# A change to a kernel

A Trainium2 kernel in raw Bass. Each change is traced through the code before it is run; then its result is given, and at the end why.

## The inputs

From the reference program:

~~~python
kernel_name = 'mk_adaln_attn_ffn_d1_seqx_r8_e46ab3'
~~~

The reference program's inputs, by name, type and shape:

~~~text
x: float32 [32, 32, 512]
itok_B_0_15: int32 [32]
L0_cond_weights: float32 [16, 32, 32]
L0_attn_wq: float32 [512, 4096]
L0_attn_wk: float32 [512, 1024]
L0_attn_wv: float32 [512, 1024]
L0_attn_wo: float32 [4096, 512]
L0_cond2_weights: float32 [16, 32, 32]
L0_ffn_qweight: float32 [512, 512]
L0_ffn_weight_scale: float32 []
L0_ffn_bias: float32 [512]
~~~

## The kernel

This version passes the check below. Parts that the changes do not touch are left out, as marked.

~~~python
from contextlib import ExitStack
import numpy as np
import concourse.bass as bass
from concourse import mybir
F32 = mybir.dt.float32
F32R = mybir.dt.float32r
BF16 = mybir.dt.bfloat16
I32 = mybir.dt.int32
ALU = mybir.AluOpType
ACT = mybir.ActivationFunctionType
AX_X = mybir.AxisListType.X
P = 128
BATCH, T, HID = 32, 32, 512
HEADS, KV, HD = 32, 8, 128
CONDS = 16
REP = HEADS // KV
ROWS = BATCH * T
TILES = ROWS // P
BPT = P // T
KC = HID // P
HALF = ROWS // 2
TPU = TILES // 2
BPU = HALF // T
ITEMS = 1 + REP
SCALE = 1.0 / float(np.sqrt(HD))
MASKED = -1.0e30
FP8_MAX = 448.0
SHIFT = float(2 ** 20)
KEPT, BY_PE = 4, (2, 4, 6)
BY_DVE = (0, 1, 3, 5, 7)
DIVIDED = (2, 1, 4, 3, 6, 5, 7)
CLIPPED = (0, 2, 1, 4, 3, 6, 5, 7)
STORE_ORDER = (0, 1, 3, 2, 4, 5, 6, 7)
LEAST = 1.5 * 2.0 ** 14
C_SVAL, C_CSEL, C_BLOCK, C_COS, C_SIN, C_IDENT, C_TRI = 0, 4, 36, 40, 72, 104, 232
C_FIRST = C_COS
C_WIDTH = C_TRI + T
V_LATE = 7
V_SLOTS = 6
V_BEFORE = (9, 11, 15, 16)
BIAS_ROWS = 33
SOFT_STEPS = 7
PRODUCTS = 7
SUMS = 7
SUM_PRODUCT = (2, 3, 4, 5, 5, 6, 7)
ITEM_SUM = (3, 5, 6, 7)
# ... lines 47 to 68 left out
def build(nc, x, itok, conds, wq, wk, wv, wo, qweight, w_scale, bias, consts, v_mem, out):
    with ExitStack() as ctx:
        def sb(name, shape, dt=F32, area=ctx):
            return area.enter_context(nc.sbuf_tensor(name, shape, dt))
        def sem(name):
            return ctx.enter_context(nc.semaphore(name))
# ... lines 75 to 84 left out
        with ExitStack() as products:
            hT_hi = sb("hT_hi", [P, KC, ROWS], F32R, products)
            hT_lo = sb("hT_lo", [P, KC, ROWS], F32R, products)
            t_hi = sb("t_hi", [P, 4, 2, HALF], F32R, products)
            t_lo = sb("t_lo", [P, 4, 2, HALF], F32R, products)
            with ExitStack() as opening:
                h_full = sb("h_full", [P, KC, ROWS], F32, opening)
                t_full = sb("t_full", [P, 4, 2, HALF], F32, opening)
                selectors = sb("selectors", [P, TILES // 2, 4, 2 * BPT, T], BF16, opening)
                wrest = sb("wrest", [P, 4, 2 * T], F32, opening)
                wpart = [sb(f"wpart{i}", [P, 4, 2 * T], BF16, opening) for i in range(3)]
                unused = sb("unused", [P, 1408], F32, opening)
                wbd1 = sb("wbd1", [P, TILES, BPT, T], F32, opening)
# ... lines 98 to 109 left out
                o_hi = sb("o_hi", [P, TPU, REP * P], F32R, steady)
# ... lines 111 to 117 left out
                wq_hi = sb("wq_hi", [P, PRODUCTS, 2, HD], F32R, steady)
                wq_lo = sb("wq_lo", [P, PRODUCTS, 2, HD], F32R, steady)
                wk_lo = sb("wk_lo", [P, KC, HD], F32R, steady)
                wo_hi = sb("wo_hi", [P, REP, HID], F32R, steady)
                wo_lo = sb("wo_lo", [P, REP, HID], F32R, steady)
                v_more = [sb(f"v_more{i}", [P, 512], F32, steady) for i in range(2)]
                raw_q = sb("raw_q", [P, 2, KC, 2 * HD], F32, steady)
                raw_k = sb("raw_k", [P, KC, HD], F32, steady)
                raw_o = sb("raw_o", [P, REP, HID], F32, steady)
        w8 = sb("w8", [P, KC, HID], BF16)
        wT = sb("wT", [P, KC, HID], BF16)
        y8 = sb("y8", [P, TILES, HID], BF16)
        raw_w8 = sb("raw_w8", [P, KC, HID])
        y_kept = sb("y_kept", [P, TPU, HID])
        y_divs = sb("y_divs", [P, TILES, HID])
        o2_hi = sb("o2_hi", [P, TPU, REP * P], F32R)
        o2_lo = sb("o2_lo", [P, TPU, REP * P], F32R)
        wo7_hi = sb("wo7_hi", [P, REP, HID], F32R)
        wo7_lo = sb("wo7_lo", [P, REP, HID], F32R)
        bank = [ctx.enter_context(nc.psum_tensor(f"bank{i}", [P, 512], F32)) for i in range(8)]
        a_ps, b_ps, c_ps, d_ps, e_ps, spare_ps = bank[0:6]
        k_ps, one_ps = a_ps, bank[6]
        product_ps = [one_ps, b_ps, c_ps, d_ps, b_ps, c_ps, e_ps]
        item_ps = [k_ps, d_ps, b_ps, c_ps, e_ps]
        o_ps = [c_ps, d_ps, spare_ps, e_ps]
        o2_ps = [b_ps, c_ps, d_ps, e_ps]
        s_ps = [spare_ps, a_ps]
        w_ps = bank[6:8]
        h_ps = bank[0:3]
        sel_ps = [bank[3], bank[4], bank[5], bank[7]]
        v_ps = bank[6:8]
        y_ps = [spare_ps, a_ps, spare_ps, a_ps, b_ps, c_ps, d_ps, e_ps]
        wT_ps = [spare_ps, a_ps]
        f_ps = [spare_ps, a_ps, bank[6], bank[7], b_ps, c_ps, d_ps, e_ps]
        dma_const, dma_cond, dma_cond_w, dma_ffn = (sem(n) for n in ("dma_const", "dma_cond", "dma_cond_w", "dma_ffn"))
        dma_x = [sem(f"dma_x{i}") for i in range(TILES // 2)]
        dma_wv = [sem(f"dma_wv{i}") for i in range(2)]
        dma_v = [sem(f"dma_v{i}") for i in range(V_SLOTS)]
        dma_vst = [sem(f"dma_vst{i}") for i in range(2)]
        dma_q = [sem(f"dma_q{i}") for i in range(2)]
        dma_k, dma_o, dma_out = sem("dma_k"), sem("dma_o"), sem("dma_out")
        const_done, ones_zeroed, warm_done = sem("const_done"), sem("ones_zeroed"), sem("warm_done")
        tok_step, sel_lhs, sel_mm, wbd_done, wbd2_done = (sem(n) for n in ("tok_step", "sel_lhs", "sel_mm", "wbd_done", "wbd2_done"))
        wpart_done, wrest_done = sem("wpart_done"), sem("wrest_done")
        h_mm, h_lo_done, h_kept = sem("h_mm"), sem("h_lo_done"), sem("h_kept")
        t_full_done, t_hi_done, t_lo_done = sem("t_full_done"), sem("t_hi_done"), sem("t_lo_done")
        wv_hi_done, wv_lo_done, v_mm, v_copied = sem("wv_hi_done"), sem("wv_lo_done"), sem("v_mm"), sem("v_copied")
        w_summed, wq_hi_done, wq_lo_done, wk_hi_done, wk_lo_done = (
            sem(n) for n in ("w_summed", "wq_hi_done", "wq_lo_done", "wk_hi_done", "wk_lo_done"))
        wo_hi_done, wo_lo_done = sem("wo_hi_done"), sem("wo_lo_done")
        prod_mm, key_mm, first_kept, sum_done = sem("prod_mm"), sem("key_mm"), sem("first_kept"), sem("sum_done")
        swap_done, rope_cos, rope_mul, rope_done = sem("swap_done"), sem("rope_cos"), sem("rope_mul"), sem("rope_done")
        scores_mm, s_turned, soft_step, exp_done = sem("scores_mm"), sem("s_turned"), sem("soft_step"), sem("exp_done")
        pv_mm, o_hi_done, o_lo_done, wo_mm, acc_done = (sem(n) for n in ("pv_mm", "o_hi_done", "o_lo_done", "wo_mm", "acc_done"))
        w8_scaled, w8_step, wT_mm, wT_done = sem("w8_scaled"), sem("w8_step"), sem("wT_mm"), sem("wT_done")
        pe_sum, act_result, ident_scaled = sem("pe_sum"), sem("act_result"), sem("ident_scaled")
        y_mm, y_copied, y_amax, tail_mm, tail_vec = (sem(n) for n in ("y_mm", "y_copied", "y_amax", "tail_mm", "tail_vec"))
        y_div_done, y_exp_done, y8_sum, y8_done = (
            sem(n) for n in ("y_div_done", "y_exp_done", "y8_sum", "y8_done"))
        bias_step, bias_done, bias_hi_done = (sem(n) for n in ("bias_step", "bias_done", "bias_hi_done"))
        f_mm, f_amax, f_kept, f_step, f_div_done, f_clip, result = (
            sem(n) for n in ("f_mm", "f_amax", "f_kept", "f_step", "f_div_done", "f_clip", "result"))
        x_rows = x.rearrange("(j b) c h -> j (b c) h", b=BPT)
        out_rows = out.rearrange("(j b) c h -> j (b c) h", b=BPT)
        wq_v = wq.rearrange("(c p) n -> p c n", p=P)
        wk_v = wk.rearrange("(c p) n -> p c n", p=P)
        wv_v = wv.rearrange("(c p) n -> p c n", p=P)
        wo_v = wo.rearrange("(h p) n -> p h n", p=P)
        qw_v = qweight.rearrange("(c p) n -> p c n", p=P)
        cond_v = conds.rearrange("(k p) n -> p k n", p=P)
        v_rows = v_mem.rearrange("t p n -> p t n")
        cos_b = cst[:, C_COS:C_COS + T].unsqueeze(1).broadcast_to([P, BPU, T])
        sin_b = cst[:, C_SIN:C_SIN + T].unsqueeze(1).broadcast_to([P, BPU, T])
# ... lines 191 to 197 left out
        by_batch = lambda a, b: a[:].rearrange("p j (h c t) -> p j h c t", h=REP, c=BPT)[:, :, :, b, :]
        half_rows = [slice(r * HALF, (r + 1) * HALF) for r in range(2)]
        wv_raw = [raw_o[:], raw_q[:].rearrange("p s c n -> p (s c n)").rearrange("p (c n) -> p c n", n=HID)]
        wv_hi, wv_lo = [wo_hi, o_hi], [wo_lo, o_lo]
        v_slot = [flat(s_exp), flat(p_tr), v_more[0][:], v_more[1][:], v_st[0][:].rearrange("p j n -> p (j n)"),
                  v_st[1][:].rearrange("p j n -> p (j n)")]
        right = [(hT_hi[:, 0:2, half_rows[0]], hT_lo[:, 0:2, half_rows[0]]), (t_hi[:, 1], t_lo[:, 1]), (t_hi[:, 2], t_lo[:, 2]),
                 (hT_hi[:, 2:4, half_rows[0]], hT_lo[:, 2:4, half_rows[0]]), (t_hi[:, 0], t_lo[:, 0]), (t_hi[:, 3], t_lo[:, 3]),
                 (hT_hi[:, 2:4, half_rows[1]], hT_lo[:, 2:4, half_rows[1]])]
        item_row = [0, 1, 0, 1]
        item_head = [0, 1, 1, 0]
        bias_row = raw_k[0:BIAS_ROWS].rearrange("p c n -> p (c n)")
        bias_sc = k_rot[0:BIAS_ROWS, 0, :]
        bias_parts = wk_hi[0:BIAS_ROWS].rearrange("p c n -> p (c n)")
        y_div = lambda t: y_divs[:, t, :]
        f_div = lambda t: wv_raw[1][:, t, :] if t < TPU else raw_o[:, t - TPU, :]
        y_exp = lambda t: f_div(t).bitcast(BF16)[:, 0:HID]
        f_keep = lambda t: y_kept[:, t, :]
        scaled_ident = first_p[:, 0:P]
        y_t = lambda t: y_kept[:, t, :] if t < TPU else y_ps[t][:]
        y_sum = [flat(p_tr), flat(s_nat[0])]
        tmp_scaled = [u[:].bitcast(BF16)[:, 0:HID] for u in (second_u, third_u)]
        tmp_sum = first_p[:]
        def left_part(h, i):
            a11, a12 = raw_q[:, h, 0:2, 0:HD], raw_q[:, h, 2:4, 0:HD]
            a22 = raw_q[:, h, 2:4, HD:2 * HD]
            return (a11, w_sum[:, 1], w_sum[:, 2], a12, w_sum[:, 0], a22, w_sum[:, 3])[i]
        def item_out(h, k):
            return k_rot[:, h, :] if k == 0 else q_rot[:, item_row[k - 1], 2 * h + item_head[k - 1], :]
        def unit_of(g, h):
            return (g - 2, 1) if h == 0 else (g - 1, 0)
        late = [range(V_BEFORE[n], V_BEFORE[n + 1]) for n in range(3)]
        block = ctx.enter_context(nc.Block())
        @block.sync
        def _(sp):
            sp.dma_start(tok_i[:], itok.unsqueeze(0).broadcast_to([P, BATCH])).then_inc(dma_cond, 16)
            sp.dma_start(cst[:, 0:C_FIRST], consts[:, 0:C_FIRST]).then_inc(dma_cond, 16)
            sp.dma_start(wcond[:], cond_v).then_inc(dma_cond_w, 16)
            for t in range(0, TILES, 2):
                sp.dma_start(xacc[:, t:t + 2, :], x_rows[t:t + 2].rearrange("t p h -> p t h")).then_inc(dma_x[t // 2], 16)
                if t == 2:
                    sp.dma_start(wv_raw[0], wv_v[:, :, 0:512]).then_inc(dma_wv[0], 16)
            sp.dma_start(cst[:, C_FIRST:C_WIDTH], consts[:, C_FIRST:C_WIDTH]).then_inc(dma_const, 16)
            sp.dma_start(wsc[:], w_scale.broadcast_to([P, 1])).then_inc(dma_const, 16)
            sp.wait_ge(dma_wv[0], 16)
            sp.dma_start(wv_raw[1], wv_v[:, :, 512:1024]).then_inc(dma_wv[1], 16)
            sp.dma_start(raw_k[:], wk_v[:, :, 0:HD]).then_inc(dma_k, 16)
            def store_values(i):
                n, t = divmod(i, TILES)
                sp.wait_ge(v_copied, i + 1)
                sp.dma_start(v_mem[t, :, n * 512:(n + 1) * 512], v_slot[i % V_SLOTS]).then_inc(dma_v[i % V_SLOTS], 16)
            def load_pair(g, h):
                sp.dma_start(raw_q[:, h], wq_v[:, :, bass.ds((2 * g + h) * 2 * HD, 2 * HD)]).then_inc(dma_q[h], 16)
            def load_values(g, r):
                sp.dma_start(v_st[r][:], v_rows[:, r * TPU:(r + 1) * TPU, bass.ds(g * HD, HD)]).then_inc(dma_vst[r], 16)
            store_values(0)
            store_values(1)
            sp.wait_ge(wv_lo_done, 2 * KC)
            load_pair(0, 0)
            store_values(2)
            store_values(3)
            load_pair(0, 1)
            store_values(4)
            store_values(5)
            sp.dma_start(raw_o[:], wo_v[:, 0:REP, :]).then_inc(dma_o, 16)
            for i in range(6, V_BEFORE[0]):
                store_values(i)
            def half(g, h, last):
                n = 2 * g + h
                if not (isinstance(g, int) and g == KV - 1):
                    sp.wait_ge(wq_lo_done, PRODUCTS * (n + 1))
                    load_pair(g + 1, h)
                    if h == 0:
                        sp.wait_ge(wk_lo_done, g + 1)
                        sp.dma_start(raw_k[:], wk_v[:, :, bass.ds((g + 1) * HD, HD)]).then_inc(dma_k, 16)
                if h == 0 and not (isinstance(g, int) and g < 2):
                    sp.wait_ge(wo_lo_done, (g - 1) * REP)
                    sp.dma_start(raw_o[:], wo_v[:, bass.ds((g - 1) * REP, REP), :]).then_inc(dma_o, 16)
                if not (isinstance(g, int) and n < 2):
                    if not (isinstance(g, int) and n < 4):
                        sp.wait_ge(pv_mm, BPT * (n - 3))
                    load_values(g - 1, h)
# ... lines 280 to 312 left out
                sp.dma_start(out_rows[t], xacc[:, t, :]).then_inc(dma_out, 16)
            sp.wait_ge(dma_out, 16 * TILES)
        @block.gpsimd
        def _(pool):
            def sum_weights(g, h):
                n = 2 * g + h
                pool.wait_ge(dma_q[h], 16 * (g + 1))
                if isinstance(g, int) and n == 0:
                    pool.wait_ge(sel_mm, TILES // 2)
                else:
                    pool.wait_ge(wq_lo_done, PRODUCTS * n)
                a11, a12 = raw_q[:, h, 0:2, 0:HD], raw_q[:, h, 2:4, 0:HD]
                a21, a22 = raw_q[:, h, 0:2, HD:2 * HD], raw_q[:, h, 2:4, HD:2 * HD]
                pool.tensor_tensor(w_sum[:, 0], a21, a22, ALU.add).then_inc(w_summed, 1)
                pool.tensor_tensor(w_sum[:, 2], a11, a21, ALU.subtract).then_inc(w_summed, 1)
                pool.wait_ge(w_summed, 4 * n + 1)
                pool.tensor_tensor(w_sum[:, 1], w_sum[:, 0], a11, ALU.subtract).then_inc(w_summed, 1)
                pool.wait_ge(w_summed, 4 * n + 3)
                pool.tensor_tensor(w_sum[:, 3], a12, w_sum[:, 1], ALU.subtract).then_inc(w_summed, 1)
            def q_low(g, h, i):
                n = PRODUCTS * (2 * g + h) + i
                pool.wait_ge(wq_hi_done, n + 1)
                pool.tensor_tensor(wq_lo[:, i], left_part(h, i), wq_hi[:, i].bitcast(F32), ALU.subtract).then_inc(wq_lo_done, 1)
            def k_low(g):
                pool.wait_ge(wk_hi_done, g + 1)
                pool.tensor_tensor(wk_lo[:], raw_k[:], wk_hi[:].bitcast(F32), ALU.subtract).then_inc(wk_lo_done, 1)
            def wo_low(g, h, lo):
                pool.wait_ge(wo_hi_done, g * REP + h + 1)
                hi = wo7_hi if lo is wo7_lo else wo_hi
                pool.tensor_tensor(lo[:, h, :], raw_o[:, h, :], hi[:, h, :].bitcast(F32), ALU.subtract).then_inc(wo_lo_done, 1)
            def rope_add(g, h, k):
                n = 5 * (2 * g + h) + k
                pool.wait_ge(rope_mul, n + 1)
                pool.tensor_tensor(item_out(h, k), item_out(h, k), q_swap[(h + k) % 2][:], ALU.add).then_inc(rope_done, 1)
            pool.wait_ge(wpart_done, 1)
            pool.tensor_tensor(wrest[:], wcond[:], wpart[0][:], ALU.subtract).then_inc(wrest_done, 1)
            pool.wait_ge(wpart_done, 2)
            pool.tensor_tensor(wpart[2][:], wrest[:], wpart[1][:], ALU.subtract).then_inc(wpart_done, 1)
            for c in range(KC):
                pool.wait_ge(wv_hi_done, c + 1)
                pool.tensor_tensor(wo_lo[:, c, :], raw_o[:, c, :], wo_hi[:, c, :].bitcast(F32), ALU.subtract).then_inc(wv_lo_done, 1)
            for c in range(KC):
                pool.wait_ge(wv_hi_done, KC + c + 1)
                pool.tensor_tensor(o_lo[:, c, :], wv_raw[1][:, c, :], o_hi[:, c, :].bitcast(F32), ALU.subtract).then_inc(wv_lo_done, 1)
            sum_weights(0, 0)
            for i in range(PRODUCTS):
                q_low(0, 0, i)
            k_low(0)
            def half(g, h, split_wo=None, split_all=None):
                follow = (g, 1) if h == 0 else (g + 1, 0)
                more = not (isinstance(g, int) and g == KV - 1 and h == 1)
                if more:
                    sum_weights(*follow)
                if split_all is not None:
                    for head in range(REP):
                        wo_low(split_all, head, wo_lo)
                if split_wo is not None:
                    wo_low(split_wo, 0, wo_lo)
                    wo_low(split_wo, 1, wo_lo)
                rope_add(g, h, 0)
                if split_wo is not None:
                    wo_low(split_wo, 2, wo_lo)
                    wo_low(split_wo, 3, wo_lo)
                if more:
                    for i in range(4):
                        q_low(*follow, i)
                for k in range(1, 5):
                    rope_add(g, h, k)
                if more:
                    if h == 1:
                        k_low(g + 1)
                    for i in range(4, PRODUCTS):
                        q_low(*follow, i)
            half(0, 0)
            half(0, 1)
            half(1, 0, split_all=0)
            half(1, 1)
            with pool.Fori(2, KV - 1) as g:
                half(g, 0)
                half(g, 1, split_wo=g - 1)
            half(KV - 1, 0)
            half(KV - 1, 1, split_wo=KV - 2)
            for head in range(REP):
                wo_low(KV - 1, head, wo7_lo)
        @block.scalar
        def _(act):
            def h_high(t):
                act.wait_ge(h_mm, t + 1)
                act.activation(hT_hi[:, :, t * P:(t + 1) * P], h_ps[t % 3][:].rearrange("p (c r) -> p c r", c=KC), ACT.Copy)
            def h_keep(t):
                act.activation(h_full[:, :, t * P:(t + 1) * P], h_ps[t % 3][:].rearrange("p (c r) -> p c r", c=KC),
                               ACT.Copy).then_inc(h_kept, 1)
            def wv_high(c):
                n = c // KC
                act.wait_ge(dma_wv[n], 16)
                act.activation(wv_hi[n][:, c % KC, :], wv_raw[n][:, c % KC, :], ACT.Copy).then_inc(wv_hi_done, 1)
            def t_high(i):
                act.wait_ge(t_full_done, i + 1)
                slot = (0, 2, 1, 3)[i]
                act.activation(t_hi[:, slot], t_full[:, slot], ACT.Copy).then_inc(t_hi_done, 1)
            act.wait_ge(dma_cond_w, 16)
            act.activation(wpart[0][:], wcond[:], ACT.Copy).then_inc(wpart_done, 1)
            act.wait_ge(wrest_done, 1)
            act.activation(wpart[1][:], wrest[:], ACT.Copy).then_inc(wpart_done, 1)
            wv_high(0)
            for t in range(2):
                h_high(t)
                h_keep(t)
            wv_high(1)
            wv_high(2)
            wv_high(3)
            for t in range(2, 4):
                h_high(t)
                h_keep(t)
            for c in range(KC, 2 * KC):
                wv_high(c)
            for t in range(4, 6):
                h_high(t)
                h_keep(t)
            def q_high(g, h, i):
                n = 2 * g + h
                if i in (0, 3, 5):
                    act.wait_ge(dma_q[h], 16 * (g + 1))
                else:
                    act.wait_ge(w_summed, 4 * n + (0, 3, 2, 0, 1, 0, 4)[i])
                if not (isinstance(g, int) and n == 0):
                    act.wait_ge(prod_mm, PRODUCTS * (n - 1) + i + 1)
                act.activation(wq_hi[:, i], left_part(h, i), ACT.Copy).then_inc(wq_hi_done, 1)
            def k_high(g):
                act.wait_ge(dma_k, 16 * (g + 1))
                if not (isinstance(g, int) and g == 0):
                    act.wait_ge(key_mm, 2 * g)
                act.activation(wk_hi[:], raw_k[:], ACT.Copy).then_inc(wk_hi_done, 1)
            def wo_high(g, hi, heads=range(REP)):
                act.wait_ge(dma_o, 16 * (g + 1))
                if isinstance(g, int) and g == 0:
                    act.wait_ge(v_mm, TILES)
                elif hi is wo7_hi:
                    act.wait_ge(scores_mm, 2 * KV)
                else:
                    act.wait_ge(wo_mm, 2 * TPU * g)
                for head in heads:
                    act.activation(hi[:, head, :], raw_o[:, head, :], ACT.Copy).then_inc(wo_hi_done, 1)
            def swap(g, h, k):
                n = 5 * (2 * g + h) + k
                if isinstance(g, int) and n == 0:
                    act.wait_ge(t_lo_done, 4)
                if k == 0:
                    act.wait_ge(key_mm, 2 * g + h + 1)
                else:
                    act.wait_ge(sum_done, SUMS * (2 * g + h) + ITEM_SUM[k - 1])
# ... lines 464 to 468 left out
            def keep_first(g, h):
                act.wait_ge(prod_mm, PRODUCTS * (2 * g + h) + 1)
                act.activation(first_p[:], one_ps[:], ACT.Copy).then_inc(first_kept, 1)
            def exponent(g, r):
                u = 2 * g + r
                act.wait_ge(soft_step, SOFT_STEPS * u + 3)
                if isinstance(g, int) and u == 0:
                    act.wait_ge(dma_v[0], 16 * len(range(0, 2 * TILES, V_SLOTS)))
                act.activation(s_exp[:], s_nat[r][:], ACT.Exp, scale=SCALE).then_inc(exp_done, 1)
            def o_high(g, r, b, ps=o_ps, hi=o_hi):
                u = 2 * g + r
                act.wait_ge(pv_mm, BPT * u + b + 1)
                act.activation(by_batch(hi, b), by_tile(ps[b]), ACT.Copy).then_inc(o_hi_done, 1)
# ... lines 482 to 537 left out
            def scale_w8(c):
                act.wait_ge(dma_ffn, 16)
                if c >= 2:
                    act.wait_ge(w8_step, 2 * (c - 1))
                act.activation(tmp_scaled[c % 2], raw_w8[:, c, :], ACT.Abs, scale=SHIFT).then_inc(w8_scaled, 1)
# ... lines 543 to 550 left out
            def y_copy(t):
                act.wait_ge(y_mm, t + 1)
                act.activation(y_t(t), y_ps[t][:], ACT.Copy).then_inc(y_copied, 1)
# ... lines 554 to 581 left out
                act.activation(f_div(t), f_keep(t) if t < KEPT else f_ps[t][:], ACT.Copy,
                               scale=col[:, 9:10]).then_inc(f_div_done, 1)
            for n, t in enumerate(BY_PE):
                act.wait_ge(pe_sum, n + 1)
                act.activation(xacc[:, t, :], f_ps[n + 1][:], ACT.Copy).then_inc(act_result, 1)
        @block.tensor
        def _(pe):
            def raise_clock(count):
                for _ in range(count):
                    pe.matmul(bank[7][:], warm[:, 0:P], warm[:], start=True, stop=True)
            pe.wait_ge(warm_done, 1)
            raise_clock(11)
            def select(i):
                pe.wait_ge(sel_lhs, i + 1)
                for n in range(3):
                    pe.wait_ge(wpart_done, n + 1)
                    for part in range(2):
                        for k in range(4):
                            mm = pe.matmul(sel_ps[i][:, part * 64:(part + 1) * 64],
                                           selectors[:, i, k, part * BPT:(part + 1) * BPT, :], wpart[n][:, k, :],
                                           start=(n == 0 and part == 0 and k == 0), stop=(n == 2 and part == 1 and k == 3))
                mm.then_inc(sel_mm, 1)
            def mix(t):
                pe.wait_ge(wbd_done, t // 2 + 1)
                pe.wait_ge(dma_x[t // 2], 16)
                if t >= 3:
                    pe.wait_ge(h_lo_done, t - 2)
                for c in range(KC):
                    mm = pe.matmul(h_ps[t % 3][:, c * P:(c + 1) * P], xacc[:, t, c * P:(c + 1) * P],
                                   wbd1[:, t, :, :], start=True, stop=True)
                mm.then_inc(h_mm, 1)
            def values(i):
                n, t = divmod(i, TILES)
                hi, lo = wv_hi[n], wv_lo[n]
                if n == 1 and t == 0:
                    pe.wait_ge(wv_lo_done, 2 * KC)
                if i == 1:
                    pe.wait_ge(wbd2_done, TILES // 2)
                pe.wait_ge(h_lo_done, t + 1)
                if i >= 2:
                    pe.wait_ge(v_copied, i - 1)
                rows = slice(t * P, (t + 1) * P)
                for c in range(KC):
                    if i == 0:
                        pe.wait_ge(wv_lo_done, c + 1)
                    pe.matmul(v_ps[i % 2][:], hT_hi[:, c, rows], hi[:, c, :], start=(c == 0), stop=False)
                    pe.matmul(v_ps[i % 2][:], hT_hi[:, c, rows], lo[:, c, :], start=False, stop=False)
                    mm = pe.matmul(v_ps[i % 2][:], hT_lo[:, c, rows], hi[:, c, :], start=False, stop=(c == KC - 1))
                mm.then_inc(v_mm, 1)
            select(0)
            select(1)
            mix(0)
            mix(1)
            select(2)
            select(3)
            mix(2)
            mix(3)
            values(0)
            values(1)
            mix(4)
            mix(5)
            values(2)
            values(3)
            mix(6)
            mix(7)
            for i in range(TPU, V_BEFORE[0]):
                values(i)
            def three_pass(dst, pairs):
                n = len(pairs)
                for i, ((l_hi, l_lo), (r_hi, r_lo)) in enumerate(pairs):
                    pe.matmul(dst, l_hi, r_hi, start=(i == 0), stop=False)
                    pe.matmul(dst, l_hi, r_lo, start=False, stop=False)
                    mm = pe.matmul(dst, l_lo, r_hi, start=False, stop=(i == n - 1))
                return mm
            def product(g, h, i):
                pe.wait_ge(wq_lo_done, PRODUCTS * (2 * g + h) + i + 1)
                r_hi, r_lo = right[i]
                three_pass(product_ps[i][:], [((wq_hi[:, i, c, :], wq_lo[:, i, c, :]), (r_hi[:, c, :], r_lo[:, c, :]))
                                              for c in range(2)]).then_inc(prod_mm, 1)
            def pair(g, h, last):
                n = 2 * g + h
                if isinstance(g, int) and n < 4:
                    pe.wait_ge(v_copied, V_BEFORE[n])
                else:
                    pe.wait_ge(acc_done, TPU * (2 * last[0] + last[1]) - 1)
                product(g, h, 0)
                if isinstance(g, int) and n == 0:
                    pe.wait_ge(t_lo_done, 3)
                elif last is None:
                    pe.wait_ge(rope_cos, 5 * n)
                product(g, h, 1)
                if last is not None:
                    u = 2 * last[0] + last[1]
                    pe.wait_ge(o_lo_done, BPT * u + 1)
                product(g, h, 2)
# ... lines 677 to 688 left out
            def key(g, h):
                pe.wait_ge(wk_lo_done, g + 1)
                if isinstance(g, int) and 2 * g + h == 0:
                    pe.wait_ge(h_kept, TILES)
                    pe.wait_ge(h_lo_done, TILES)
                else:
                    pe.wait_ge(rope_cos, 5 * (2 * g + h) - 4)
                    if h == 0:
                        pe.wait_ge(s_turned, 2 * g)
                three_pass(k_ps[:], [((wk_hi[:, c, :], wk_lo[:, c, :]), (hT_hi[:, c, half_rows[h]], hT_lo[:, c, half_rows[h]]))
                                     for c in range(KC)]).then_inc(key_mm, 1)
            def scores(g, r):
                if r == 0:
                    pe.wait_ge(rope_done, 5 * (2 * g + 2))
                for j in range(TPU):
                    for b in range(BPT):
                        cols = slice((j * BPT + b) * T, (j * BPT + b + 1) * T)
                        mm = pe.matmul(s_ps[r][T * b:T * (b + 1), j * P:(j + 1) * P], k_rot[:, r, cols], q_rot[:, r, :, cols],
                                       start=True, stop=True)
                mm.then_inc(scores_mm, 1)
            def attend(g, r, ps=o_ps):
                u = 2 * g + r
                pe.wait_ge(dma_vst[r], 16 * (g + 1))
                pe.wait_ge(soft_step, SOFT_STEPS * (u + 1))
                for j in range(TPU):
                    for b in range(BPT):
                        own = slice(T * b, T * (b + 1))
                        mm = pe.matmul(ps[b][:, j * P:(j + 1) * P], v_st[r][own, j, :], p_tr[own, j * REP:(j + 1) * REP, :],
                                       start=True, stop=True)
                        if j == TPU - 1:
                            mm.then_inc(pv_mm, 1)
            def project_out(g, r, j, left=(o_hi, o_lo), weights=(wo_hi, wo_lo)):
                n = TPU * (2 * g + r) + j
                if j == 0:
                    pe.wait_ge(wo_lo_done, REP * (g + 1))
                    pe.wait_ge(o_lo_done, BPT * (2 * g + r + 1))
                if isinstance(g, int) and n < 2:
                    pe.wait_ge(v_copied, 2 * TILES)
                else:
                    pe.wait_ge(acc_done, n - 1)
                three_pass(w_ps[j % 2][:],
                           [((left[0][:, j, h * P:(h + 1) * P], left[1][:, j, h * P:(h + 1) * P]),
                             (weights[0][:, h, :], weights[1][:, h, :])) for h in range(REP)]).then_inc(wo_mm, 1)
            def half(g, h, last=None, fill=(), fill_last=()):
# ... lines 733 to 740 left out
                for i in fill:
                    values(i)
                if last is not None:
                    project_out(*last, 0)
# ... lines 745 to 749 left out
                for i in fill_last:
                    values(i)
                if last is not None and not (isinstance(g, int) and n == 2 * KV - 1):
                    project_out(*last, 3)
# ... lines 754 to 762 left out
            def mix2(t):
                pe.wait_ge(acc_done, TPU * 2 * (KV - 1) + t + 1)
                if t in (2, 3):
                    pe.wait_ge(y_copied, t - 1)
                for c in range(KC):
                    mm = pe.matmul(y_ps[t][:, c * P:(c + 1) * P], xacc[:, t, c * P:(c + 1) * P],
                                   wbd2[:, t, :, :], start=True, stop=True)
                mm.then_inc(y_mm, 1)
            def turn_w8():
                pe.wait_ge(w8_step, 2 * KC)
                pe.wait_ge(const_done, 1)
                pe.wait_ge(y_copied, TPU)
                pe.wait_ge(y_amax, TPU)
                for c in range(KC):
                    dst = wT_ps[c // 2][:].bitcast(BF16)
                    for d in range(KC):
                        mm = pe.transpose(dst[:, (c % 2) * 512 + d * P:(c % 2) * 512 + (d + 1) * P],
                                          w8[:, c, d * P:(d + 1) * P], ident_bf[:])
                    if c % 2:
                        mm.then_inc(wT_mm, 1)
            pe.wait_ge(rope_cos, 5 * 2 * KV)
            attend(KV - 2, 1, o2_ps)
# ... lines 785 to 808 left out
            def spread_max(n):
                ps = w_ps[1] if n == 0 else f_ps[0]
                pe.wait_ge(tail_vec, 5 * n + 1)
                pe.matmul(ps[:, 0:P], col[:, 4 * n:4 * n + 1].broadcast_to([P, P]), ident,
                          start=True, stop=True).then_inc(tail_mm, 1)
            def hold_clock(dst, count):
                for _ in range(count):
                    pe.matmul(dst, w8[:, 0, 0:P], w8[:, 0, :], start=True, stop=True)
# ... lines 817 to 819 left out
            for t in range(TILES):
                if t == 0:
                    pe.wait_ge(wT_done, KC)
                    pe.wait_ge(y8_done, 1)
                    for c in range(KC):
                        pe.matmul(f_ps[t][:], y8[:, t, c * P:(c + 1) * P], wT[:, c, :], start=(c == 0), stop=False)
                    pe.wait_ge(bias_done, 2)
                    pe.matmul(f_ps[t][:], ones_r[:], bias_parts, start=False, stop=True).then_inc(f_mm, 1)
                else:
                    pe.wait_ge(y_exp_done, t + 1)
                    hold_clock(f_ps[t][:], 1)
                    pe.matmul(f_ps[t][:], ones_r[:], bias_parts, start=True, stop=False)
                    pe.wait_ge(y8_done, t + 1)
                    for c in range(KC):
                        mm = pe.matmul(f_ps[t][:], y8[:, t, c * P:(c + 1) * P], wT[:, c, :], start=False,
                                       stop=(c == KC - 1))
                    mm.then_inc(f_mm, 1)
            def place_old(n):
                pe.wait_ge(f_kept, n + 2)
                for c in range(KC):
                    part = slice(c * P, (c + 1) * P)
                    pe.matmul(f_ps[n + 1][:, part], ident, xacc[:, BY_PE[n], part], start=(c == 0), stop=False)
            place_old(0)
            spread_max(1)
# ... lines 844 to 846 left out
            for n, t in enumerate(BY_PE):
                pe.wait_ge(f_clip, CLIPPED.index(t) + 1)
                for c in range(KC):
                    part = slice(c * P, (c + 1) * P)
                    mm = pe.matmul(f_ps[n + 1][:, part], scaled_ident, f_div(t)[:, part], start=False, stop=(c == KC - 1))
                mm.then_inc(pe_sum, 1)
        @block.vector
        def _(dve):
# ... lines 855 to 865 left out
            dve.wait_ge(tok_step, 2)
            def select_pair(i):
                eq_b = tok_eq[:, :, 2 * i * BPT:2 * (i + 1) * BPT].unsqueeze(3).broadcast_to([P, 4, 2 * BPT, T])
                dve.tensor_tensor(selectors[:, i], eq_b, csel_b, ALU.mult).then_inc(sel_lhs, 1)
            def spread_blocks(i, w):
                src = sel_ps[i][:, 0:2 * 64].rearrange("p (t w d) -> p t w d", w=2, d=T)[:, :, w, :]
                dst = (wbd1 if w == 0 else wbd2)[:, 2 * i:2 * i + 2]
                return dve.tensor_tensor(dst, src.unsqueeze(2).broadcast_to([P, 2, BPT, T]), block_b, ALU.mult)
            def spread_first(i):
                dve.wait_ge(sel_mm, i + 1)
                spread_blocks(i, 0).then_inc(wbd_done, 1)
            def h_low(t):
                dve.wait_ge(h_kept, t + 1)
                cols = slice(t * P, (t + 1) * P)
                dve.tensor_tensor(hT_lo[:, :, cols], h_ps[t % 3][:].rearrange("p (c r) -> p c r", c=KC),
                                  hT_hi[:, :, cols].bitcast(F32), ALU.subtract).then_inc(h_lo_done, 1)
            def v_copy(i):
                dve.wait_ge(v_mm, i + 1)
                if i >= V_SLOTS:
                    dve.wait_ge(dma_v[i % V_SLOTS], 16 * (i // V_SLOTS))
                dve.tensor_copy(v_slot[i % V_SLOTS], v_ps[i % 2][:]).then_inc(v_copied, 1)
            def t_sum(i):
                r0, r1 = half_rows
                if i == 0:
                    dve.wait_ge(h_kept, TILES)
                elif i >= 2:
                    dve.wait_ge(t_full_done, (0, 0, 1, 3)[i])
                slot = (0, 2, 1, 3)[i]
                a, b = ((h_full[:, 0:2, r1], h_full[:, 0:2, r0]), (h_full[:, 2:4, r1], h_full[:, 0:2, r1]),
                        (h_full[:, 2:4, r1], t_full[:, 0]), (t_full[:, 1], h_full[:, 2:4, r0]))[i]
                dve.tensor_tensor(t_full[:, slot], a, b, ALU.subtract).then_inc(t_full_done, 1)
            def t_low(i):
                dve.wait_ge(t_hi_done, i + 1)
                slot = (0, 2, 1, 3)[i]
                dve.tensor_tensor(t_lo[:, slot], t_full[:, slot], t_hi[:, slot].bitcast(F32), ALU.subtract).then_inc(t_lo_done, 1)
            select_pair(0)
            select_pair(1)
            spread_first(0)
            select_pair(2)
            spread_first(1)
            select_pair(3)
            spread_first(2)
            spread_first(3)
            h_low(0)
            h_low(1)
            for i in range(TILES // 2):
                spread_blocks(i, 1).then_inc(wbd2_done, 1)
            h_low(2)
            h_low(3)
            v_copy(0)
            v_copy(1)
            h_low(4)
            h_low(5)
            v_copy(2)
            v_copy(3)
            h_low(6)
            h_low(7)
            t_sum(0)
            v_copy(4)
            t_sum(1)
            v_copy(5)
            t_sum(2)
            v_copy(6)
            t_sum(3)
            t_low(0)
            v_copy(7)
            t_low(1)
            v_copy(8)
            t_low(2)
            t_low(3)
            def block_sum(g, h, step):
                n = 2 * g + h
                dve.wait_ge(prod_mm, PRODUCTS * n + SUM_PRODUCT[step])
                if step == 0:
                    dve.wait_ge(first_kept, n + 1)
                    op = dve.tensor_tensor(second_u[:], b_ps[:], first_p[:], ALU.add)
                elif step == 1:
                    dve.wait_ge(sum_done, SUMS * n + 1)
                    op = dve.tensor_tensor(third_u[:], c_ps[:], second_u[:], ALU.add)
                elif step == 2:
                    op = dve.tensor_tensor(d_ps[:], d_ps[:], first_p[:], ALU.add)
# ... lines 947 to 951 left out
                elif step == 5:
                    op = dve.tensor_tensor(c_ps[:], third_u[:], c_ps[:], ALU.subtract)
                elif step == 6:
                    dve.wait_ge(sum_done, SUMS * n + 4)
                    op = dve.tensor_tensor(e_ps[:], e_ps[:], second_u[:], ALU.add)
                op.then_inc(sum_done, 1)
            def rope(g, h, k):
                n = 5 * (2 * g + h) + k
                b = (h + k) % 2
                dve.wait_ge(swap_done, n + 1)
                if not (isinstance(g, int) and g == 0):
                    dve.wait_ge(scores_mm, 2 * g)
                dve.tensor_tensor(by_t(item_out(h, k)), by_t(item_ps[k][:]), cos_b, ALU.mult).then_inc(rope_cos, 1)
                dve.tensor_tensor(by_t(q_swap[b][:]), by_t(q_swap[b][:]), sin_b, ALU.mult).then_inc(rope_mul, 1)
            def turn_scores(g, r):
                dve.wait_ge(scores_mm, 2 * g + r + 1)
                if not (isinstance(g, int) and g == 0):
                    dve.wait_ge(soft_step, SOFT_STEPS * (2 * g + r - 1))
                dve.transpose(flat(s_nat[r]), s_ps[r][:]).then_inc(s_turned, 1)
            def soft(g, r, step):
# ... lines 972 to 981 left out
                elif step == 2:
                    op = dve.tensor_tensor(nat[:], nat[:], s_max[:].unsqueeze(2).broadcast_to([P, TPU * REP, T]),
                                           ALU.subtract)
                elif step == 3:
                    dve.wait_ge(exp_done, u + 1)
# ... lines 987 to 999 left out
            def o_low(g, r, b, ps=o_ps, hi=o_hi, lo=o_lo):
                u = 2 * g + r
                dve.wait_ge(o_hi_done, BPT * u + b + 1)
                dve.tensor_tensor(by_batch(lo, b), by_tile(ps[b]), by_batch(hi, b).bitcast(F32),
                                  ALU.subtract).then_inc(o_lo_done, 1)
            def accumulate(g, r, j):
                n = TPU * (2 * g + r) + j
                tile = r * TPU + j
                dve.wait_ge(wo_mm, n + 1)
                dve.tensor_tensor(xacc[:, tile, :], xacc[:, tile, :], w_ps[j % 2][:], ALU.add).then_inc(acc_done, 1)
            def half(g, h, last=None, weights=None, fill=(), fill_last=(), soft_first=None):
                def soft_part(*steps):
                    if weights is not None:
                        for step in steps:
                            soft(*weights, step)
                def add_out(j):
                    if last is not None:
                        accumulate(*last, j)
# ... lines 1018 to 1067 left out
            def round_w8(c):
                dve.wait_ge(w8_scaled, c + 1)
                scaled, plain = tmp_scaled[c % 2], raw_w8[:, c, :]
                if c > 0:
                    dve.wait_ge(w8_step, 2 * c)
                dve.scalar_tensor_tensor(out=tmp_sum, in0=scaled, scalar=LEAST, in1=plain, op0=ALU.max,
                                         op1=ALU.add).then_inc(w8_step, 1)
                dve.wait_ge(w8_step, 2 * c + 1)
                dve.scalar_tensor_tensor(out=w8[:, c, :], in0=scaled, scalar=LEAST, in1=tmp_sum, op0=ALU.max,
                                         op1=ALU.subtract).then_inc(w8_step, 1)
            def y_largest(t):
                dve.wait_ge(y_mm if t >= TPU else y_copied, t + 1)
                dve.tensor_reduce(y_max[:, t:t + 1], y_t(t), AX_X, ALU.max,
                                  apply_absolute_value=True).then_inc(y_amax, 1)
# ... lines 1082 to 1120 left out
            def spread_largest(n, per_tile, ready):
                ps = w_ps[1] if n == 0 else f_ps[0]
                dve.wait_ge(ready, TILES)
                dve.tensor_reduce(col[:, 4 * n:4 * n + 1], per_tile[:], AX_X, ALU.max).then_inc(tail_vec, 1)
                dve.wait_ge(tail_mm, n + 1)
                dve.tensor_reduce(col[:, 4 * n:4 * n + 1], ps[:, 0:P], AX_X, ALU.max).then_inc(tail_vec, 1)
                dve.wait_ge(tail_vec, 5 * n + 2)
                return col[:, 4 * n:4 * n + 1]
# ... lines 1129 to 1134 left out
            def f_largest(t):
                dve.wait_ge(f_mm, t + 1)
                dve.tensor_reduce(f_max[:, t:t + 1], f_ps[t][:], AX_X, ALU.max,
                                  apply_absolute_value=True).then_inc(f_amax, 1)
# ... lines 1139 to 1142 left out
            for t in range(TILES):
# ... lines 1144 to 1156 left out
                elif t == 1:
                    dve.tensor_scalar(col[:, 5:6], col[:, 8:9], 1.0 / FP8_MAX, None, ALU.mult).then_inc(bias_step, 1)
                    dve.wait_ge(bias_hi_done, 1)
                    low = slice(BIAS_ROWS - 1, BIAS_ROWS)
                    dve.tensor_tensor(bias_parts[low], bias_sc[low], bias_parts[low].bitcast(F32),
                                      ALU.subtract).then_inc(bias_done, 1)
                else:
                    f_largest(t - 2)
                dve.wait_ge(y8_sum, t + 1)
                dve.scalar_tensor_tensor(out=y8[:, t, :], in0=y_exp(t), scalar=LEAST, in1=y_sum[t % 2], op0=ALU.max,
                                         op1=ALU.subtract).then_inc(y8_done, 1)
            f_largest(TILES - 2)
            f_largest(TILES - 1)
# ... lines 1170 to 1175 left out
            def clip(t):
                n = DIVIDED.index(t) + 1
                dve.wait_ge(f_div_done, n)
                dve.tensor_scalar(f_div(t), f_div(t), FP8_MAX, -FP8_MAX, ALU.min, ALU.max).then_inc(f_clip, 1)
            def add_back(t):
                dve.wait_ge(f_clip, CLIPPED.index(t) + 1)
                dve.scalar_tensor_tensor(out=xacc[:, t, :], in0=f_div(t), scalar=col[:, 7:8], in1=xacc[:, t, :],
                                         op0=ALU.mult, op1=ALU.add).then_inc(result, 1)
# ... lines 1184 to 1200 left out
_INS = ["x", "itok_B_0_15", "conditions", "L0_attn_wq", "L0_attn_wk", "L0_attn_wv", "L0_attn_wo",
        "L0_ffn_qweight", "L0_ffn_weight_scale", "L0_ffn_bias"]
def kernel(**inputs):
    import concourse.bacc as bacc
    from concourse.bass_utils import run_bass_kernel_spmd
    nc = bacc.Bacc("TRN2", target_bir_lowering=False, num_devices=1)
    arrays, args = {}, []
    both = np.concatenate([inputs["L0_cond_weights"], inputs["L0_cond2_weights"]], axis=2)
# ... lines 1209 to 1215 left out
    for name, a in arrays.items():
        args.append(nc.dram_tensor(name, a.shape, mybir.dt.from_np(a.dtype), kind="ExternalInput").ap())
    v_mem = nc.dram_tensor("values_0", (TILES, P, KV * HD), F32, kind="Internal").ap()
    out = nc.dram_tensor("out_0", (BATCH, T, HID), F32, kind="ExternalOutput").ap()
# ... lines 1220 to 1223 left out
~~~

## The check

Each version is built for the chip and then run in the instruction-level simulator with its race detector on. The run must end, and the outputs must be finite and agree with the reference within bounds. A version can fail by a data race, a semaphore race, a deadlock, NaN or inf, wrong values, a read of memory that it has not written, or a refusal by the build. The simulator fills memory that was never written with NaN and refuses most reads of bytes that still belong to an earlier tile. The race detector takes semaphore waits and drains, with what follows from them, as order. Queue order serves between TensorE's matmuls and transposes, except in the row-tile case below; on another engine it does not order a compute instruction's write after an earlier compute instruction's read, whatever the distance. It also counts as data races, when nothing orders them, two engines on one PSUM bank and 32-partition quadrant, reads included; two matmuls from different row tiles of one tiling mode into one bank and quadrant; and two Pool instructions in which different Q7 cores both read or both write the same 16 partitions, the cores being counted from each operand's start partition. A wait on an engine's compute instruction covers its earlier compute instructions. Most reads of SBUF or PSUM bytes last written under another tensor's name are refused, padding included.

## Change 1, to the kernel above

~~~diff
--- before.py
+++ after.py
@@ -151,7 +151,7 @@
         f_ps = [spare_ps, a_ps, bank[6], bank[7], b_ps, c_ps, d_ps, e_ps]
         dma_const, dma_cond, dma_cond_w, dma_ffn = (sem(n) for n in ("dma_const", "dma_cond", "dma_cond_w", "dma_ffn"))
         dma_x = [sem(f"dma_x{i}") for i in range(TILES // 2)]
-        dma_wv = [sem(f"dma_wv{i}") for i in range(2)]
+        dma_wv = [sem(f"dma_wv{i}") for i in range(3)]
         dma_v = [sem(f"dma_v{i}") for i in range(V_SLOTS)]
         dma_vst = [sem(f"dma_vst{i}") for i in range(2)]
         dma_q = [sem(f"dma_q{i}") for i in range(2)]
@@ -236,11 +236,12 @@
             for t in range(0, TILES, 2):
                 sp.dma_start(xacc[:, t:t + 2, :], x_rows[t:t + 2].rearrange("t p h -> p t h")).then_inc(dma_x[t // 2], 16)
                 if t == 2:
-                    sp.dma_start(wv_raw[0], wv_v[:, :, 0:512]).then_inc(dma_wv[0], 16)
+                    for i in range(2):
+                        sp.dma_start(wv_raw[0][:, 2 * i:2 * i + 2], wv_v[:, 2 * i:2 * i + 2, 0:512]).then_inc(dma_wv[i], 16)
             sp.dma_start(cst[:, C_FIRST:C_WIDTH], consts[:, C_FIRST:C_WIDTH]).then_inc(dma_const, 16)
             sp.dma_start(wsc[:], w_scale.broadcast_to([P, 1])).then_inc(dma_const, 16)
-            sp.wait_ge(dma_wv[0], 16)
-            sp.dma_start(wv_raw[1], wv_v[:, :, 512:1024]).then_inc(dma_wv[1], 16)
+            sp.wait_ge(dma_wv[1], 16)
+            sp.dma_start(wv_raw[1], wv_v[:, :, 512:1024]).then_inc(dma_wv[2], 16)
             sp.dma_start(raw_k[:], wk_v[:, :, 0:HD]).then_inc(dma_k, 16)
             def store_values(i):
                 n, t = divmod(i, TILES)
@@ -346,8 +347,6 @@
                 pool.tensor_tensor(item_out(h, k), item_out(h, k), q_swap[(h + k) % 2][:], ALU.add).then_inc(rope_done, 1)
             pool.wait_ge(wpart_done, 1)
             pool.tensor_tensor(wrest[:], wcond[:], wpart[0][:], ALU.subtract).then_inc(wrest_done, 1)
-            pool.wait_ge(wpart_done, 2)
-            pool.tensor_tensor(wpart[2][:], wrest[:], wpart[1][:], ALU.subtract).then_inc(wpart_done, 1)
             for c in range(KC):
                 pool.wait_ge(wv_hi_done, c + 1)
                 pool.tensor_tensor(wo_lo[:, c, :], raw_o[:, c, :], wo_hi[:, c, :].bitcast(F32), ALU.subtract).then_inc(wv_lo_done, 1)
@@ -404,7 +403,7 @@
                                ACT.Copy).then_inc(h_kept, 1)
             def wv_high(c):
                 n = c // KC
-                act.wait_ge(dma_wv[n], 16)
+                act.wait_ge(dma_wv[(0, 0, 1, 1, 2, 2, 2, 2)[c]], 16)
                 act.activation(wv_hi[n][:, c % KC, :], wv_raw[n][:, c % KC, :], ACT.Copy).then_inc(wv_hi_done, 1)
             def t_high(i):
                 act.wait_ge(t_full_done, i + 1)
@@ -414,16 +413,15 @@
             act.activation(wpart[0][:], wcond[:], ACT.Copy).then_inc(wpart_done, 1)
             act.wait_ge(wrest_done, 1)
             act.activation(wpart[1][:], wrest[:], ACT.Copy).then_inc(wpart_done, 1)
-            wv_high(0)
             for t in range(2):
                 h_high(t)
                 h_keep(t)
-            wv_high(1)
-            wv_high(2)
-            wv_high(3)
+            for c in range(KC):
+                wv_high(c)
             for t in range(2, 4):
                 h_high(t)
                 h_keep(t)
+            act.wait_ge(sel_mm, TILES // 2)
             for c in range(KC, 2 * KC):
                 wv_high(c)
             for t in range(4, 6):
@@ -615,29 +613,43 @@
                 hi, lo = wv_hi[n], wv_lo[n]
                 if n == 1 and t == 0:
                     pe.wait_ge(wv_lo_done, 2 * KC)
-                if i == 1:
-                    pe.wait_ge(wbd2_done, TILES // 2)
                 pe.wait_ge(h_lo_done, t + 1)
-                if i >= 2:
-                    pe.wait_ge(v_copied, i - 1)
+                pe.wait_ge(v_copied, i - 1)
                 rows = slice(t * P, (t + 1) * P)
                 for c in range(KC):
-                    if i == 0:
-                        pe.wait_ge(wv_lo_done, c + 1)
                     pe.matmul(v_ps[i % 2][:], hT_hi[:, c, rows], hi[:, c, :], start=(c == 0), stop=False)
                     pe.matmul(v_ps[i % 2][:], hT_hi[:, c, rows], lo[:, c, :], start=False, stop=False)
                     mm = pe.matmul(v_ps[i % 2][:], hT_lo[:, c, rows], hi[:, c, :], start=False, stop=(c == KC - 1))
                 mm.then_inc(v_mm, 1)
+            def first_values_high(i):
+                pe.wait_ge(h_lo_done, i + 1)
+                if i == 1:
+                    pe.wait_ge(wbd2_done, TILES // 2)
+                rows = slice(i * P, (i + 1) * P)
+                for c in range(KC):
+                    if i == 0:
+                        pe.wait_ge(wv_hi_done, c + 1)
+                    pe.matmul(v_ps[i][:], hT_hi[:, c, rows], wv_hi[0][:, c, :], start=(c == 0), stop=False)
+                    pe.matmul(v_ps[i][:], hT_lo[:, c, rows], wv_hi[0][:, c, :], start=False, stop=False)
+            def first_values_low(i):
+                rows = slice(i * P, (i + 1) * P)
+                for c in range(KC):
+                    if i == 0:
+                        pe.wait_ge(wv_lo_done, c + 1)
+                    mm = pe.matmul(v_ps[i][:], hT_hi[:, c, rows], wv_lo[0][:, c, :], start=False, stop=(c == KC - 1))
+                mm.then_inc(v_mm, 1)
             select(0)
-            select(1)
             mix(0)
             mix(1)
+            select(1)
             select(2)
-            select(3)
             mix(2)
             mix(3)
-            values(0)
-            values(1)
+            select(3)
+            first_values_high(0)
+            first_values_high(1)
+            first_values_low(0)
+            first_values_low(1)
             mix(4)
             mix(5)
             values(2)
@@ -899,15 +911,18 @@
                 slot = (0, 2, 1, 3)[i]
                 dve.tensor_tensor(t_lo[:, slot], t_full[:, slot], t_hi[:, slot].bitcast(F32), ALU.subtract).then_inc(t_lo_done, 1)
             select_pair(0)
+            dve.wait_ge(wrest_done, 1)
+            dve.wait_ge(wpart_done, 2)
+            dve.tensor_tensor(wpart[2][:], wrest[:], wpart[1][:], ALU.subtract).then_inc(wpart_done, 1)
+            spread_first(0)
             select_pair(1)
-            spread_first(0)
             select_pair(2)
             spread_first(1)
+            h_low(0)
             select_pair(3)
             spread_first(2)
+            h_low(1)
             spread_first(3)
-            h_low(0)
-            h_low(1)
             for i in range(TILES // 2):
                 spread_blocks(i, 1).then_inc(wbd2_done, 1)
             h_low(2)
~~~

### Trace

1. Hunks in diff order.
- `dma_wv` grows from two semaphores to three.
- SP: the `raw_o` load is cut into chunk halves on `dma_wv[0]` and `[1]`. The `raw_q` load now waits `dma_wv[1]` and increments `dma_wv[2]`.
- Pool: `wpart[2]` and its wait leave.
- ACT `wv_high`: semaphore index by table.
- ACT order: `wv_high(0..3)` now sit together after tile 1, and `act.wait_ge(sel_mm, TILES // 2)` precedes `wv_high(4..7)`.
- PE `values` loses its i = 0 and i = 1 cases. `first_values_high/low` use banks 6 and 7. The selects are spread among the mixes.
- DVE: `wpart[2]` arrives, and `spread_first`, `select_pair` and `h_low` are interleaved.

2. Does each half of `raw_o` have a completed load before its read? i=0 fills chunks 0:2 and i=1 fills 2:4. The table `(0, 0, 1, 1, 2, 2, 2, 2)[c]` gives chunks 0,1 → `dma_wv[0]`, 2,3 → `[1]`, and 4..7 → `[2]`, the `raw_q` load. Each semaphore gets exactly one 16, and the Trainium skill's DMA page says that only the full 16 means the data landed. Pool's `wo_lo` at c=2 waits `wv_hi_done` 3, which ACT posts after its wait on `dma_wv[1]`. Source and destination slices are both [128, 2, 512]. Closed by the table.

3. Could the later reload of `raw_o` or `raw_q` overtake a read? `load_pair(0, 0)` follows `sp.wait_ge(wv_lo_done, 2 * KC)`, and all eight low parts follow their high parts. The `raw_o` reload stands later on SP. Closed.

4. Is the moved `wpart[2]` fed and counted properly? DVE waits `wrest_done` 1 (Pool wrote `wrest`) and `wpart_done` 2 (ACT wrote `wpart[1]`). Its operands are F32 and BF16 SBUF tensors with BF16 out, as on Pool before. `wpart_done` goes 1, 2 by ACT and 3 by DVE, and the third increment follows a wait for 2. So Pool's wait for 1 and PE's waits for 1, 2, 3 each have one meaning. No semaphore race.

5. Does PE's new order deadlock with DVE's?
- DVE posts `sel_lhs` 1 and `wpart_done` 3; PE `select(0)` gives `sel_mm` 1; `spread_first(0)` gives `wbd_done` 1.
- PE `mix(0)`, `mix(1)` need `wbd_done` 1 and `dma_x[0]`. DVE meanwhile makes `sel_lhs` 2 and 3.
- PE `select(1)`, `select(2)` give `sel_mm` 3. `spread_first(1)` gives `wbd_done` 2.
- DVE `h_low(0)` needs `h_kept` 1, from ACT after `h_mm` 1. PE `mix(2)` needs `wbd_done` 2; `mix(3)` needs also `h_lo_done` 1. Both come.
- DVE `select_pair(3)` gives `sel_lhs` 4; `spread_first(2)` has `sel_mm` 3; `h_low(1)` needs `h_kept` 2, already produced from `mix(1)`.
- PE `select(3)` gives `sel_mm` 4, and `spread_first(3)` and the four `wbd2` blocks follow.
No cycle here.

6. Does the ACT order close a cycle? `wv_high(0..3)` wait only for loads. Then tiles 2 and 3 need `h_mm` 4, from `mix(3)`, which needs `h_lo_done` 1 from tile 0, finished before. The wait `sel_mm` 4 needs `select(3)`, which asks nothing of ACT beyond `wpart_done` 2. PE `first_values_high(0)` needs `wv_hi_done` 4, which ACT posts before tiles 2 and 3. DVE `h_low(2)`, `h_low(3)` need `h_kept` 4, then `v_copy(0)` needs `v_mm` 1 from `first_values_low(0)`, which waits Pool's `wv_lo_done` 1..4. Pool needs only `wv_hi_done`. Closed.

7. Do the first matmuls keep bank 7 apart? `sel_ps[3]` and `v_ps[1]` are both bank 7. DVE reads it in `spread_first(3)` and `spread_blocks(3, 1)`; the latter posts `wbd2_done` 4. `first_values_high(1)` waits `wbd2_done` 4 before its first write. `first_values_high(0)` touches bank 6 only. `raise_clock` wrote bank 7 earlier on PE, and `select(3)` opens with a start. Closed.

8. Are the split accumulation groups sound? Bank 6 opens with start at c=0 and takes eight high matmuls, then bank 7 opens, then bank 6 gets its four low ones. The Trainium skill's PSUM page says a start clears bits of its own bank and written quadrants only, so bank 7's start leaves bank 6 alone. `mm` in the low helper is the last matmul, with stop at c=3. Twelve products per tile, as before. `wv_hi_done` c+1 and `wv_lo_done` c+1 cover the weights at i=0, and i=1 comes later in PE order. `h_lo_done` i+1 covers `hT_lo`, and through `h_kept` also `hT_hi`.

9. Does the reduced `values` guard bank reuse? It now begins at i=2: `v_copied` 1 for bank 6. At i=3 it is 2 for bank 7, at i=8 it is 7. `fill` ranges begin at 9. The counts agree with the old condition.

10. Banks 0 to 2: `mix(3)` overwrites bank 0 after `h_lo_done` 1, and `h_low(0)` itself waited `h_kept` 1, so ACT and DVE reads are both past. `mix(4)` waits 2 for bank 1, `mix(5)` waits 3 for bank 2. DVE's early `h_low(0)` reads bank 0 after ACT's `h_keep(0)`. PE works on banks 3 and 4 while DVE reads others. Closed.

11. `opening` and `steady` share bytes, so does any write now precede the last select? Formerly `mix(3)` followed `select(3)`, so ACT's `o_hi` writes after tile 3 were behind all selects. Now `mix(3)` is ahead of `select(3)`, and a write of `o_hi` over `selectors` or `wpart` would be loose. The added `act.wait_ge(sel_mm, TILES // 2)` stands before `wv_high(4)` and restores the order. Pool's `o_lo` waits `wv_hi_done` 5 and inherits it. DVE's read of `wrest` also lies before it, through `wpart_done` 3 and PE.

12. Others on those bytes: `wo_hi` and `wo_lo` were formerly written without a wait on the selects, and the passing version would have raced had they lain over live selector bytes. Their writes now come no earlier relative to the write of `wpart[2]`: `wo_lo` needs `wv_hi_done` 1, after ACT's tile 1, hence after `select(0)` and so after `wpart[2]`. `v_copy(0)` follows `v_mm` 1, behind `select(3)` on PE. `sum_weights(0, 0)` keeps its `sel_mm` wait. The exact offsets are in left-out lines, but no write is left with less order than before.

13. Is a wait lost with the removed Pool block? Pool's `wpart_done` 2 ordered ACT's read of `wrest` before later Pool writes. Those reach it now through `wv_hi_done`, posted by ACT later. Closed.

14. Weighing: no fault found. The riskiest new access is ACT's write of `o_hi` over opening buffers with `mix(3)` ahead of `select(3)`, closed by `act.wait_ge(sel_mm, TILES // 2)`. The second is bank 7, closed by `wbd2_done`. The forecast is a pass.

Verdict before the run: it passes the check (chance of passing: 91 in 100).

### Result

The version passed the check. It also gave the right result on a Trainium2 chip.

## Why change 1 passed

A near version failed with a data race:

~~~text
RaceCondition: Single-core race (core 0)
WRITE(o_hi) without proper synchronization with prior op READ(selectors) which is PE instruction #116, but this WRITE is only synchronized with PE instructions through #99.
Prior Instruction I-1525 :  PE Matmult wait:S[wpart_done]>=3 out=[dt.float32@bank7_set:[[512, 128], [1, 64]]] in=[dt.bfloat16@wpart2_set:[[256, 128], [1, 64]], dt.bfloat16@selectors_set+3072:[[4096, 128], [1, 128]]] start_tensor_calc=False stop_tensor_calc=False tile_size=(128, 128) tile_position=(0, 0) 
[cut]
~~~

From that version to this one:

~~~diff
--- before.py
+++ after.py
@@ -422,4 +422,5 @@
                 h_high(t)
                 h_keep(t)
+            act.wait_ge(sel_mm, TILES // 2)
             for c in range(KC, 2 * KC):
                 wv_high(c)
~~~

The easiest break was ACT's write of `o_hi` over bytes of the opening area. Formerly `select(3)` stood before `mix(2)` and `mix(3)`, so ACT's waits on `h_mm` for tiles 2 and 3 also covered every selector read. Now `mix(3)` is issued before `select(3)`, so `h_mm` 4 no longer covers it. The added `act.wait_ge(sel_mm, TILES // 2)` stands before `wv_high(4)`, the first `o_hi` write, and waits for the increment on the last matmul of `select(3)`.

The near version lacks exactly that wait. Its message names WRITE(o_hi) against READ(selectors) by PE instruction #116, ordered only through #99. Counting PE matmuls from 1 gives 11 + 24 + 8 + 48 + 8 = 99, the end of `mix(3)`. #116 is then the seventeenth of `select(3)`, its first with `wpart[2]`. That fits the printed `wpart2_set`, `bank7_set` and `selectors_set+3072`, since each selector index holds 4 × 8 × 32 = 1024 elements. The message therefore shows the overlap that the left-out allocations hide.

The deciding rule is the check's, which takes semaphore waits with what follows from them as order. Bank 7 is kept safe separately by `wbd2_done` 4 before `first_values_high(1)`.

The trace in hindsight. Step 11 decided it, and the near version's message confirms its suspected overlap of `o_hi` with `selectors`.

Step 12 is false in "no write is left with less order than before". ACT's `wo_hi` writes for chunks 1 to 3 formerly followed `mix(1)` with `select(1)` ahead of it; now `mix(1)` follows only `select(0)`. Step 12 also rested on left-out allocations. The pass settles that doubt for the checker.

Step 6 is false in "which asks nothing of ACT beyond `wpart_done` 2". `select(3)` also waits for `sel_lhs` 4, which DVE posts in `select_pair(3)` behind `h_low(0)`, and that waits for ACT's `h_kept` 1. ACT posts `h_kept` 1 well before its wait on `sel_mm`, so no cycle follows.

Step 10 is false in "PE works on banks 3 and 4 while DVE reads others". After `mix(0)` and `mix(1)`, PE's selects use banks 4 and 5; bank 3 belongs to the finished `select(0)`, and DVE itself reads it in `spread_first(0)`.

To carry over. When producer instructions are reordered on a queue, check every write into reused memory that was ordered only through a later instruction's semaphore. Here, moving `select(3)` behind `mix(3)` removed the cover that `h_mm` gave, and a direct wait on `sel_mm` replaced it.
